# A change to a kernel

A Trainium2 kernel in Tile. Each change is traced through the code before it is run; then its result is given, and at the end why.

## The inputs

From the reference program:

~~~python
kernel_name = 'mk_conv_attn_hybrid_d4_conv_nchw96_c501c8'
~~~

The reference program's inputs, by name, type and shape:

~~~text
x: float32 [4, 96, 64, 64]
L0_conv_norm1_g: float32 [96]
L0_conv_norm1_b: float32 [96]
L0_conv_in_proj_w: float32 [384, 96]
L0_conv_in_proj_b: float32 [384]
L0_conv_conv_w: float32 [192, 1, 3, 3]
L0_conv_conv_b: float32 [192]
L0_conv_x_proj_w: float32 [4, 38, 192]
L0_conv_dt_projs_w: float32 [4, 192, 6]
L0_conv_dt_projs_b: float32 [4, 192]
L0_conv_A_logs: float32 [4, 192, 16]
L0_conv_Ds: float32 [4, 192]
L0_conv_out_norm_g: float32 [192]
L0_conv_out_norm_b: float32 [192]
L0_conv_out_proj_w: float32 [96, 192]
L0_conv_out_proj_b: float32 [96]
L0_conv_norm2_g: float32 [96]
L0_conv_norm2_b: float32 [96]
L0_conv_mlp_w1: float32 [384, 96]
L0_conv_mlp_b1: float32 [384]
L0_conv_mlp_w2: float32 [96, 384]
L0_conv_mlp_b2: float32 [96]
L1_conv_in_proj_w: float32 [192, 96]
L1_conv_conv_w: float32 [96, 1, 3, 3]
L1_conv_conv_b: float32 [96]
L1_conv_x_proj_w: float32 [2, 8, 96]
L1_conv_dt_proj_w: float32 [2, 96, 6]
L1_conv_dt_proj_b: float32 [2, 96]
L1_conv_A_logs: float32 [192, 1]
L1_conv_Ds: float32 [192]
L1_conv_out_norm_w: float32 [96]
L1_conv_out_norm_b: float32 [96]
L1_conv_out_proj_w: float32 [96, 96]
L1_conv_scale_w: float32 [1, 96, 1, 1]
L2_attn_w1: float32 [192, 96]
L2_attn_bn1_gamma: float32 [192]
L2_attn_bn1_beta: float32 [192]
L2_attn_bn1_mean: float32 [192]
L2_attn_bn1_var: float32 [192]
L2_attn_r: float32 [192, 192]
L2_attn_i: float32 [192, 192]
L2_attn_rb: float32 [192]
L2_attn_ib: float32 [192]
L2_attn_w2: float32 [96, 192]
L2_attn_bn2_gamma: float32 [96]
L2_attn_bn2_beta: float32 [96]
L2_attn_bn2_mean: float32 [96]
L2_attn_bn2_var: float32 [96]
L2_ffn_W1: float32 [384, 96]
L2_ffn_b1: float32 [384]
L2_ffn_W2: float32 [96, 384]
L2_ffn_b2: float32 [96]
L3_attn_Wqkv: float32 [96, 288]
L3_attn_bqkv: float32 [288]
L3_attn_Wff: float32 [96, 96]
L3_attn_bff: float32 [96]
L3_ffn_W1: float32 [384, 96]
L3_ffn_b1: float32 [384]
L3_ffn_W2: float32 [96, 384]
L3_ffn_b2: float32 [96]
~~~

## The kernel

This version passes the check below. Parts that the changes do not touch are left out, as marked.

~~~python
from contextlib import ExitStack
import numpy as np
import concourse.bass as bass
import concourse.tile as tile
from concourse import mybir
from concourse._compat import with_exitstack
F32 = mybir.dt.float32
F16 = mybir.dt.float16
E5M2 = mybir.dt.float8e5
AF = mybir.ActivationFunctionType
ALU = mybir.AluOpType
PSUM = bass.MemoryType.PSUM
DRAM = bass.MemoryType.DRAM
B, C, HH, WW = 4, 96, 64, 64
L = HH * WW
DI = 192
NS = 16
CH = 1024
HC = 512
NCH = L // CH
NG = L // HC
OVERLAP = False
FRONT_YIELDS, POST_YIELDS = 1, 1
LN_EXP = "natural_log_exp_and_others"
TABLES = {AF.Exp: LN_EXP, AF.Ln: LN_EXP}
OTHER = (AF.Silu, AF.Gelu)
_VECS = [
    ("g1", 1), ("b1", 1), ("bi", 4), ("cb", 2), ("Ds", 12), ("A", 96), ("ones", 1),
    ("og", 3), ("ob", 3), ("opb", 1), ("g2", 1), ("b2", 1), ("mb1", 3), ("mb2", 1),
# ... lines 30 to 36 left out
NVEC = _n
@with_exitstack
def tile_hybrid(ctx: ExitStack, tc: tile.TileContext, I: dict, out: bass.AP):
    nc = tc.nc
    mm = nc.tensor.matmul
    table = dict(now=None, load=None, before=[], users=[])
    order = mybir.DependencyInfo(mybir.DependencyClass.NoSync, mybir.DependencyReason.DATA)
    def act(o, i, func, **kw):
        want = TABLES.get(func, func if func in OTHER else None)
        if want is None:
            return nc.scalar.activation(o, i, func, **kw)
        if want != table["now"]:
            load = None
            if func in TABLES:
                load = nc.scalar.preload_act_table_set(want)
                for u in table["users"]:
                    tc.add_manual_dep(load.ins, u, order, reason="table")
            table.update(now=want, load=load, before=table["users"], users=[])
        r = nc.scalar.activation(o, i, func, **kw)
        if table["load"] is not None:
            tc.add_manual_dep(r.ins, table["load"].ins.name, order, reason="table")
        else:
            for u in table["before"]:
                tc.add_manual_dep(r.ins, u, order, reason="table")
        table["users"].append(r.ins.name)
        return r
    def pools(*specs):
        st = ExitStack()
        got = [st.enter_context(tc.tile_pool(**s)) for s in specs]
        return st, got
    def sb(name, bufs=1, **kw):
        return dict(name=name, bufs=bufs, **kw)
    def bg(name, bufs=1):
        return dict(name=name, bufs=bufs, side="right", reuse_waits="tile")
    def psum(name, bufs):
        return dict(name=name, bufs=bufs, space=PSUM)
    const = ctx.enter_context(tc.tile_pool(name="const", bufs=1))
    dram = ctx.enter_context(tc.tile_pool(name="dram", bufs=1, space=DRAM))
    def load_const(name, shape, src=None):
        t = const.tile(shape, F32, name=name)
        nc.sync.dma_start(t, I[src or name])
        return t
    vec = load_const("vec", [128, NVEC])
    cent = load_const("cent", [C, C])
    avg = load_const("avg", [C, C])
    avgy = load_const("avgy", [128, 128])
    sel4 = load_const("sel4", [128, 32])
    eps5 = const.tile([128, 1], F32, name="eps5")
    nc.vector.memset(eps5, 1e-5)
    one = const.tile([128, 1], F32, name="one")
    nc.vector.memset(one, 1.0)
    def V(name, rows=128, j=0, n=1):
        c, w = _COL[name]
        assert j + n <= w
        return vec[0:rows, c + j : c + j + n]
    negA = const.tile([128, 96], F32, name="negA")
    act(negA, V("A", n=96), AF.Exp)
    nc.vector.tensor_scalar_mul(negA, negA, -1.0)
    l1A = const.tile([128, 2], F32, name="l1A")
    act(l1A, V("l1A", n=2), AF.Exp)
    nc.vector.tensor_scalar_mul(l1A, l1A, -1.0)
    dsum = const.tile([128, 4], F32, name="dsum")
# ... lines 99 to 101 left out
    xi_d = [dram.tile([2, NG, DI, HC], F32, name=f"xi_d{b}") for b in range(B)]
    z_d = [dram.tile([NG, DI, HC], F32, name=f"z_d{b}") for b in range(B)]
    y_d = [dram.tile([128, 3, 2048], F32, name=f"y_d{b}") for b in range(B)]
    x1_d = [dram.tile([C, L], F32, name=f"x1_d{b}") for b in range(B)]
    t_d = [dram.tile([C, L], F32, name=f"t_d{b}") for b in range(B)]
    t2_d = [dram.tile([C, L], F32, name=f"t2_d{b}") for b in range(B)]
    f1_d = [dram.tile([64, 2, 64, DI], F32, name=f"f1_d{b}") for b in range(B)]
    g1_d = [dram.tile([2, 64, 64, DI], F32, name=f"g1_d{b}") for b in range(B)]
    bank_pool = [None]
    def bank():
        return bank_pool[0].tile([128, HC], F32, tag="bg", name="bg")
    def load_packed(t, src, c):
        for p in range(2):
            for hf in range(2):
                r = p * 64 + hf * 32
                v = src[2 * c + hf].rearrange("(j p d) t -> p d j t", j=3, p=2)
                nc.sync.dma_start(t[r : r + 32], v[p])
    def wt(pool, rows, name, cols=HC, **kw):
        return pool.tile([rows, cols], F32, tag=name, name=name, **kw)
    def rstd(pv, rows, wk):
        rs = wt(wk, rows, "rs")
        act(rs, pv[0:rows], AF.Ln, bias=eps5[0:rows])
        act(rs, rs, AF.Exp, scale=-0.5)
        return rs
    def variance(pc, wk):
        sq = wt(wk, C, "sq")
        act(sq, pc[0:C], AF.Square)
        pv = bank()
        mm(pv[0:C], lhsT=avg, rhs=sq, start=True, stop=True)
        return pv
    def norm(x, o, wk, **kw):
        pc = bank()
        mm(pc[0:C], lhsT=cent, rhs=x, start=True, stop=True)
        yield
        pv = variance(pc, wk)
        yield
        rs = rstd(pv, C, wk)
        nc.vector.tensor_tensor(o, pc[0:C], rs, ALU.mult, **kw)
    def front(b):
        stx, (px_,) = pools(bg("fx"))
        xp01 = px_.tile([128, 66, 66], F32, name="xp01")
        xp2 = px_.tile([128, 34, 66], F32, name="xp2")
        st, (wp, wk) = pools(bg("f1"), bg("f1w", 2))
        w_in = wp.tile([C, 384], F32, name="w_in")
        nc.sync.dma_start(w_in, I["w_inT"])
        pb = bank()
        for col, lo, m, r in ((0, 0, 128, 0), (1, 128, 64, 0), (1, 128, 64, 64), (2, 192, 128, 0), (3, 320, 64, 0), (3, 320, 64, 64)):
            mm(pb[r : r + m, col : col + 1], lhsT=w_in[:, lo : lo + m], rhs=V("b1", C), start=True, stop=True)
        bias = wp.tile([128, 4], F32, name="bias")
        nc.vector.tensor_add(bias, pb[:, 0:4], V("bi", n=4))
        nc.vector.tensor_scalar(w_in, w_in, V("g1", C), None, ALU.mult)
        for xp, n in ((xp01, 66), (xp2, 34)):
            nc.gpsimd.memset(xp[:, :, 0:1], 0.0)
# ... lines 155 to 160 left out
        for gp in range(4):
            x = wk.tile([C, 2, HC], F32, tag="x", name="x")
            nc.sync.dma_start(x, xv[:, gp])
            xn = wk.tile([C, 2, HC], F32, tag="xn", name="xn")
            yield
            for h in range(2):
                yield from norm(x[:, h], xn[:, h], wk)
            yield
            for h in range(2):
                g = gp + 4 * h
                pi = bank()
                mm(pi, lhsT=w_in[:, 0:128], rhs=xn[:, h], start=True, stop=True)
                act(
                    xp01[:, 1 + 8 * g : 9 + 8 * g, 1:65], pi.rearrange("p (h w) -> p h w", w=WW),
                    AF.Identity, bias=bias[:, 0:1],
                )
            yield
            pi = bank()
            for h in range(2):
                mm(pi[64 * h : 64 * h + 64], lhsT=w_in[:, 128:192], rhs=xn[:, h], start=True, stop=True)
            act(
                xp2[:, 1 + 8 * gp : 9 + 8 * gp, 1:65], pi.rearrange("p (h w) -> p h w", w=WW),
                AF.Identity, bias=bias[:, 1:2],
            )
            if gp in (0, 3):
                r, row, src = (0, 33, xn[:, 1, 0:64]) if gp == 0 else (64, 0, xn[:, 0, 448:512])
                pe = bank()
                mm(pe[r : r + 64, 0:64], lhsT=w_in[:, 128:192], rhs=src, start=True, stop=True)
                act(xp2[r : r + 64, row, 1:65], pe[r : r + 64, 0:64], AF.Identity, bias=bias[r : r + 64, 1:2])
            yield
            pz = [bank() for _ in range(3)]
            for h in range(2):
                mm(pz[h], lhsT=w_in[:, 192:320], rhs=xn[:, h], start=True, stop=True)
            for h in range(2):
                mm(pz[2][64 * h : 64 * h + 64], lhsT=w_in[:, 320:384], rhs=xn[:, h], start=True, stop=True)
            yield
            zs = []
            for i in range(3):
                z = wt(wk, 128, "z")
                act(z, pz[i], AF.Silu, bias=bias[:, 2 + i // 2 : 3 + i // 2])
                zs.append(z)
            for h in range(2):
                g = gp + 4 * h
                nc.sync.dma_start(z_d[b][g, 0:128], zs[h])
                nc.sync.dma_start(z_d[b][g, 128:192], zs[2][64 * h : 64 * h + 64])
            yield
        st.close()
        for part in range(2):
            rows = 64 if part == 0 else 32
            st, (wp, wk) = pools(bg(f"f2{part}"), bg(f"f2w{part}", 2))
            dg = wp.tile([128, 9, 128], F32, name="dg")
            nc.sync.dma_start(dg, I[("dg01", "dg2")[part]])
            xt = wp.tile([128, 64, rows], F32, name="xt")
            xp = (xp01, xp2)[part]
            for g in range(0, rows // 8, 2):
                pcs = []
                for i in range(2):
                    pc = bank()
                    for t in range(9):
                        kh, kw = divmod(t, 3)
                        r = 8 * (g + i) + kh
                        mm(
                            pc.rearrange("p (h w) -> p h w", w=WW), lhsT=dg[:, t, :],
                            rhs=xp[:, r : r + 8, kw : kw + 64], start=(t == 0), stop=(t == 8),
                        )
                        if t % 3 == 2:
                            yield
                    pcs.append(pc)
                for i in range(2):
                    q = g + i
                    xi = wt(wk, 128, "xi")
                    act(xi, pcs[i], AF.Silu, bias=V("cb", j=part))
                    if part == 0:
                        nc.sync.dma_start(xi_d[b][0, q, 0:128], xi)
                    else:
                        for h in range(2):
                            nc.sync.dma_start(xi_d[b][0, q + 4 * h, 128:192], xi[64 * h : 64 * h + 64])
# ... lines 238 to 241 left out
            if part == 0:
                v = xi_d[b][1, :, 0:128, :].rearrange("g d t -> d g t")
                xf = xt.rearrange("p (g w) h -> p g (w h)", g=NG)
                for i in range(2):
                    nc.sync.dma_start(v[:, 4 * i : 4 * i + 4], xf[:, 4 * i : 4 * i + 4])
            else:
                v = xi_d[b][1, :, 128:192, :].rearrange("g d (w h) -> d g w h", h=HH)
                for h in range(2):
# ... lines 250 to 253 left out
            yield
            st.close()
        stx.close()
    def scan_pools():
        return pools(
            sb("ck", 2), sb("ring", 5), sb("w", 6), sb("Y", 1),
            psum("hp", 2), psum("yp", 1), dict(name="sd", bufs=3, space=DRAM),
        )
    def scan(b, sp, tick):
        ck, ring, wk, yp_, ph, py_, dp = sp
        Y = yp_.tile([128, 3, 2048], F32, tag="Y", name="Y")
        state = None
        steps = []
        for k in range(4):
            for s in range(NCH):
                steps.append((k, s, NCH - 1 - s if k >= 2 else s))
        weights = {}
        def prelude(i):
            k, s, c = steps[i]
            if s == 0:
                xw = ck.tile([128, 3, 128], F32, tag="xw", name="xw")
                nc.sync.dma_start(xw, I["xw"][:, k])
                dtw = ck.tile([64, 3, 128], F32, tag="dtw", name="dtw")
                nc.sync.dma_start(dtw, I["dtw"][:, k])
                weights[k] = xw, dtw
            xw, dtw = weights[k]
            xi = ck.tile([128, 3, HC], F32, tag="xi", name="xi")
            load_packed(xi, xi_d[b][k % 2], c)
            d = dict(xi=xi)
            made[i] = d
            yield
            px = bank()
            for j in range(3):
                mm(px, lhsT=xw[:, j, :], rhs=xi[:, j, :], start=(j == 0), stop=(j == 2))
            xd = ck.tile([128, HC], F32, tag="xd", name="xd")
            act(xd, px, AF.Identity, bias=V("ones"))
            bc = dp.tile([32, 2, HC], F32, tag="bc", name="bc")
            for hf in range(2):
                nc.sync.dma_start(bc[:, hf], xd[64 + 32 * hf : 96 + 32 * hf])
            d["bc"] = bc.rearrange("n f t -> n (f t)")
            yield
            dtu = ck.tile([128, 2, 3, HC], F32, tag="dtu", name="dtu", bufs=1)
            rl = ck.tile([128, 3, HC], F32, tag="rl", name="rl", bufs=1)
            for j in range(3):
                pd = bank()
                mm(pd, lhsT=dtw[:, j, :], rhs=xd[0:64], start=True, stop=True)
                act(dtu[:, 0, j], pd, AF.Abs)
                act(rl[:, j], pd, AF.Relu)
                yield
            act(dtu[:, 0], dtu[:, 0], AF.Exp, scale=-1.0)
            yield
            act(dtu[:, 0], dtu[:, 0], AF.Ln, bias=one)
            nc.gpsimd.tensor_add(dtu[:, 0], dtu[:, 0], rl)
            yield
            nc.gpsimd.tensor_mul(dtu[:, 1], dtu[:, 0], xi)
            dd = dp.tile([2, 3, 2, 32, 2, HC], F32, tag="dd", name="dd")
# ... lines 310 to 317 left out
        def load_du(i, m):
            j, p = divmod(m, 2)
            res = []
            for t, tag in ((0, "dt"), (1, "u")):
                x = ck.tile([128, CH], F32, tag=tag, name=tag)
                src = made[i]["dd"][t, j, p].rearrange("d f t -> d (f t)")
                nc.sync.dma_start(x, src.unsqueeze(1).to_broadcast([32, 4, CH]))
                res.append(x)
            made[i][m] = res
        def load_bc(i, q):
            src = made[i]["bc"]
            for t, tag in ((0, "bb"), (1, "cc")):
                x = ring.tile([128, CH], F32, tag=tag, name=tag)
                r = t * NS + 4 * q
                nc.sync.dma_start(x, src[r : r + 4].unsqueeze(0).to_broadcast([32, 4, CH]))
                made[i][tag, q] = x
        made = {}
        gens = {}
        def advance(i):
            if i < len(steps):
                if i not in gens:
                    gens[i] = prelude(i)
                next(gens[i], None)
        for _ in range(12):
            advance(0)
# ... lines 343 to 345 left out
        for i, (k, s, c) in enumerate(steps):
            rev, col = k >= 2, k % 2 == 1
            d = made[i]
            if s == 0:
                state = ck.tile([128, 24], F32, tag="state", name="state")
            py = None
            for m in range(6):
                j, p = divmod(m, 2)
                if p == 0:
                    py = py_.tile([128, HC], F32, tag="py", name="py")
# ... lines 356 to 360 left out
                for q in range(4):
                    n = m * 4 + q
                    h = ph.tile([128, CH], F32, tag="h", name="h")
                    act(h, dt, AF.Exp, scale=negA[:, k * 24 + n : k * 24 + n + 1])
                    w = wk.tile([128, CH], F32, tag="w", name="w")
# ... lines 366 to 402 left out
    def tail(b, stats):
        st, (wp, wk) = pools(bg("ta"), bg("tw", 2))
        wo = wp.tile([128, 2, 3, C], F32, name="wo")
        nc.sync.dma_start(wo, I["wo"])
        m1 = wp.tile([C, 384], F32, name="m1")
        nc.sync.dma_start(m1, I["mlp1T"])
        m2 = wp.tile([128, 3, C], F32, name="m2")
        nc.sync.dma_start(m2, I["mlp2T"])
        pb = bank()
        for f in range(3):
            mm(pb[:, f : f + 1], lhsT=m1[:, f * 128 : f * 128 + 128], rhs=V("b2", C), start=True, stop=True)
        bias = wp.tile([128, 3], F32, name="bias")
        nc.vector.tensor_add(bias, pb[:, 0:3], V("mb1", n=3))
        nc.vector.tensor_scalar(m1, m1, V("g2", C), None, ALU.mult)
        for c in range(4):
            y = wp.tile([128, 3, HC], F32, tag="y", name="y")
            nc.sync.dma_start(y, y_d[b][:, :, c * HC : (c + 1) * HC])
            z = wp.tile([128, 3, HC], F32, tag="z", name="z")
# ... lines 421 to 425 left out
            yc = wp.tile([128, 3, HC], F32, tag="yc", name="yc")
# ... lines 427 to 434 left out
            for j in range(3):
                nc.vector.scalar_tensor_tensor(yc[:, j], yc[:, j], V("og", j=j), rs, ALU.mult, ALU.mult)
                nc.vector.scalar_tensor_tensor(yc[:, j], yc[:, j], V("ob", j=j), z[:, j], ALU.add, ALU.mult)
                yield
            for hf in range(2):
                g = 2 * c + hf
                s = slice(g * HC, (g + 1) * HC)
                x = wt(wk, C, "x")
                nc.sync.dma_start(x, I["x"][b][:, s])
                po = bank()
                for j in range(3):
                    mm(po[0:C], lhsT=wo[:, hf, j], rhs=yc[:, j], start=(j == 0), stop=(j == 2))
                nc.vector.scalar_tensor_tensor(x, po[0:C], V("opb", C), x, ALU.add, ALU.add)
                yield
                hn = wt(wk, C, "hn")
                yield from norm(x, hn, wk)
                yield
                phs = []
                for f in range(3):
                    ph = bank()
                    mm(ph, lhsT=m1[:, f * 128 : f * 128 + 128], rhs=hn, start=True, stop=True)
                    phs.append(ph)
                yield
                hid = wp.tile([128, 3, HC], F32, tag="hid", name="hid")
                for f in range(3):
                    act(hid[:, f], phs[f], AF.Gelu, bias=bias[:, f : f + 1])
                yield
                po = bank()
                for f in range(3):
                    mm(po[0:C], lhsT=m2[:, f], rhs=hid[:, f], start=(f == 0), stop=(f == 2))
                nc.vector.scalar_tensor_tensor(x, po[0:C], V("mb2", C), x, ALU.add, ALU.add)
                nc.sync.dma_start(x1_d[b][:, s], x)
                nc.vector.bn_stats(stats[:, g, :], x)
                yield
        st.close()
    def l1(b, stats, pp):
        gavg = pp.tile([C, C], F32, name="gavg")
        nc.sync.dma_start(gavg, I["c_gavg"])
        w_in = pp.tile([C, DI], F32, name="l1w")
        nc.sync.dma_start(w_in, I["l1_inT"])
        mv = pp.tile([C, 2], F32, name="mv")
        nc.vector.bn_aggr(mv, stats)
        pg = bank()
        mm(pg[0:C, 0:1], lhsT=gavg, rhs=mv[:, 0:1], start=True, stop=True)
        gm = pp.tile([C, 4], F32, name="gm")
# ... lines 480 to 485 left out
        mm(pv[0:C, 0:1], lhsT=gavg, rhs=gm[:, 2:3], start=True, stop=True)
        act(gm[:, 3:4], pv[0:C, 0:1], AF.Ln, bias=eps5[0:C])
        act(gm[:, 3:4], gm[:, 3:4], AF.Exp, scale=-0.5)
        nc.vector.tensor_scalar(w_in, w_in, gm[:, 3:4], None, ALU.mult)
        pb = bank()
        for i in range(2):
            mm(pb[0:C, i : i + 1], lhsT=w_in[:, i * C : (i + 1) * C], rhs=gm[:, 0:1], start=True, stop=True)
        bias = pp.tile([C, 2], F32, name="l1bias")
        nc.vector.tensor_scalar_mul(bias, pb[0:C, 0:2], -1.0)
        yield
        stu, (pu,) = pools(bg("l1u"))
        u = pu.tile([C + 1, L], F32, name="u")
        nc.gpsimd.memset(u[C : C + 1], 1.0)
        st, (wp, wk) = pools(bg("l1c"), bg("l1cw", 3))
        xp = wp.tile([C, 66, 66], F32, name="xp")
        dg = wp.tile([C, 9, C], F32, name="dg")
# ... lines 502 to 506 left out
        for g in range(NG):
            x = wt(wk, C, "x")
            nc.sync.dma_start(x, x1_d[b][:, g * HC : (g + 1) * HC])
            pi = bank()
# ... lines 511 to 516 left out
        for g in range(0, NG, 2):
# ... lines 518 to 530 left out
            for i in range(2):
                q = g + i
                act(u[0:C, q * HC : (q + 1) * HC], pcs[i][0:C], AF.Silu, bias=V("l1cb", C))
            yield
        st.close()
        st, (wp, wk) = pools(bg("l1s"), bg("l1sw", 2))
        yf = wp.tile([C, L], F32, name="yf")
        w_out = wp.tile([C, C], F32, name="w_out")
        nc.sync.dma_start(w_out, I["l1_outT"])
        xr = wp.tile([6, 2, C], F32, name="xr")
        nc.sync.dma_start(xr, I["l1_xr"])
        dr = wp.tile([6, 2, C], F32, name="dr")
        nc.sync.dma_start(dr, I["l1_dr"])
        xbc = wp.tile([C, 2, 2], F32, name="xbc")
        nc.sync.dma_start(xbc, I["l1_xbc"])
        dtc = wp.tile([C + 1, 2, C], F32, name="dtc")
# ... lines 547 to 551 left out
        bcw = wp.tile([C, 2, 2, C], F32, name="bcw")
# ... lines 553 to 555 left out
        centd = wp.tile([C, C], F32, name="centd")
        nc.vector.tensor_scalar(centd, cent, dsum[0:C, 3:4], None, ALU.mult)
        yield
        hprev = None
        for k in range(2):
            for i in range(NG):
                g = NG - 1 - i if k else i
                s = slice(g * HC, (g + 1) * HC)
                pd = bank()
                mm(pd[0:C], lhsT=dtc[:, k], rhs=u[:, s], start=True, stop=True)
                a = wt(wk, C, "a")
                act(a, pd[0:C], AF.Abs)
                act(a, a, AF.Exp, scale=-1.0)
                act(a, a, AF.Ln, bias=one[0:C])
                dt = wt(wk, C, "dt")
                nc.vector.scalar_tensor_tensor(dt, pd[0:C], 0.0, a, ALU.max, ALU.add)
                yield
                act(a, dt, AF.Exp, scale=l1A[0:C, k : k + 1])
                nc.gpsimd.tensor_mul(dt, dt, u[0:C, s])
                pbb = bank()
                mm(pbb[0:C], lhsT=bcw[:, k, 0], rhs=u[0:C, s], start=True, stop=True)
                nc.vector.tensor_mul(dt, dt, pbb[0:C])
                yield
                h = wt(wk, C, "h")
                if k:
                    first = hprev[:, 0:1] if i else 0.0
                    nc.vector.tensor_tensor_scan(h[:, ::-1], a[:, ::-1], dt[:, ::-1], first, ALU.mult, ALU.add)
                else:
                    first = hprev[:, HC - 1 : HC] if i else 0.0
                    nc.vector.tensor_tensor_scan(h, a, dt, first, ALU.mult, ALU.add)
                hprev = h
                pcc = bank()
                mm(pcc[0:C], lhsT=bcw[:, k, 1], rhs=u[0:C, s], start=True, stop=True)
                if k == 0:
                    nc.vector.tensor_mul(yf[:, s], h, pcc[0:C])
                    yield
                    continue
                yb = wt(wk, C, "yb")
                nc.vector.tensor_mul(yb, h, pcc[0:C])
                yield
                x = wt(wk, C, "x")
                nc.sync.dma_start(x, x1_d[b][:, s])
                pz = bank()
                mm(pz[0:C], lhsT=w_in[:, C : 2 * C], rhs=x, start=True, stop=True)
                pc = bank()
                mm(pc[0:C], lhsT=centd, rhs=u[0:C, s], start=True, stop=False)
                mm(pc[0:C], lhsT=cent, rhs=yf[:, s], start=False, stop=False)
                mm(pc[0:C], lhsT=cent, rhs=yb, start=False, stop=True)
                yield
                z = wt(wk, C, "z")
                act(z, pz[0:C], AF.Silu, bias=bias[:, 1:2])
                yield
                pv = variance(pc, wk)
                yield
                rs = rstd(pv, C, wk)
                nc.vector.scalar_tensor_tensor(rs, pc[0:C], V("l1og", C), rs, ALU.mult, ALU.mult)
                nc.vector.scalar_tensor_tensor(z, rs, V("l1ob", C), z, ALU.add, ALU.mult)
                yield
                po = bank()
                mm(po[0:C], lhsT=w_out, rhs=z, start=True, stop=True)
                nc.vector.scalar_tensor_tensor(x, po[0:C], V("l1sc", C), x, ALU.mult, ALU.add)
                nc.sync.dma_start(t_d[b][:, s], x)
                yield
        st.close()
        stu.close()
    def l2_front(b):
        st, (wp, wk) = pools(bg("l2f"), bg("l2fw", 2))
        stb, (wb,) = pools(bg("l2fb"))
        w1 = wp.tile([C + 1, DI], F32, name="w1")
        nc.sync.dma_start(w1[0:C], I["l2_w1T"])
        bn = wb.tile([C + 1, 4, DI], F32, name="bn")
        nc.sync.dma_start(bn, I["bn1"].partition_broadcast(C + 1))
        sc = wb.tile([C + 1, DI], F32, name="sc")
        act(sc, bn[:, 3, :], AF.Ln, bias=eps5[0 : C + 1])
        act(sc, sc, AF.Exp, scale=-0.5)
        nc.vector.tensor_mul(sc, sc, bn[:, 0, :])
        nc.vector.tensor_mul(w1[0:C], w1[0:C], sc[0:C])
        nc.vector.tensor_mul(bn[:, 2, :], bn[:, 2, :], sc)
        nc.vector.tensor_sub(w1[C : C + 1], bn[C : C + 1, 1, :], bn[C : C + 1, 2, :])
        stb.close()
        rij = wp.tile([128, 1, DI], F32, name="rij")
        nc.sync.dma_start(rij[0:64, 0, :], I["l2_rd"].partition_broadcast(64))
        nc.sync.dma_start(rij[64:128, 0, :], I["l2_id"].partition_broadcast(64))
        mf1 = wp.tile([128, 128], F32, name="mf1")
        nc.sync.dma_start(mf1, I["c_mf1"])
        xa = wp.tile([C + 1, L], F32, name="xa")
        nc.gpsimd.memset(xa[C : C + 1], 1.0)
        yield
        for i in range(NG):
            g = NG - 1 - i
            s = slice(g * HC, (g + 1) * HC)
            x = wt(wk, C, "x")
            nc.sync.dma_start(x, t_d[b][:, s])
            yield from norm(x, xa[0:C, s], wk)
            yield
        for q in range(8):
            hs = wk.tile([128, 8, DI], F32, tag="hs", name="hs")
# ... lines 653 to 668 left out
            fo = wk.tile([128, 8, DI], F32, tag="fo", name="fo")
# ... lines 670 to 679 left out
    def l2_middle(b):
        st, (wp, wk) = pools(bg("l2m"), bg("l2mw", 2))
        sel = wp.tile([2, 128], F32, name="sel")
        nc.sync.dma_start(sel, I["c_sel"])
        rib = wp.tile([2, 2, DI], F32, name="rib")
# ... lines 685 to 687 left out
        for kq in range(16):
            wf = wk.tile([128, 4, 128], F32, tag="wf", name="wf")
            nc.sync.dma_start(wf, I["c_wf"][kq])
            wi = wk.tile([128, 4, 128], F32, tag="wi", name="wi")
            nc.sync.dma_start(wi, I["c_wi"][kq])
            a = wk.tile([128, 4, DI], F32, tag="a", name="a")
            nc.sync.dma_start(a, f1_d[b][4 * kq : 4 * kq + 4].rearrange("k r n c -> (r n) k c"))
            o = wk.tile([128, 4, DI], F32, tag="o", name="o")
            yield
            for h in range(2):
# ... lines 698 to 702 left out
                g = wk.tile([128, 2 * DI], F32, tag="g", name="g")
# ... lines 704 to 713 left out
            for ri in range(2):
                nc.sync.dma_start(
                    g1_d[b][ri, 4 * kq : 4 * kq + 4].rearrange("k n c -> n k c"), o[ri * 64 : ri * 64 + 64]
                )
        st.close()
    ffw = {}
    def ffn_weights(lay):
        w1 = const.tile([C, 384], E5M2, name=f"fw1{lay}")
        w2 = const.tile([128, 3, C], E5M2, name=f"fw2{lay}")
        bf = const.tile([128, 4], F32, name=f"fbf{lay}")
        st, (wp,) = pools(bg(f"fw{lay}"))
        t1 = wp.tile([C, 384], F32, name="t1")
        nc.sync.dma_start(t1, I[f"f{lay}_w1T"])
        nc.vector.tensor_copy(w1, t1, saturate=False)
        t2 = wp.tile([128, 3, C], F32, name="t2")
        nc.sync.dma_start(t2, I[f"f{lay}_w2T"])
        nc.vector.tensor_copy(w2, t2, saturate=False)
        bq = wp.tile([128, 4], E5M2, name="bq")
        nc.vector.tensor_copy(bq[:, 0:3], V(f"f{lay}b1", n=3), saturate=False)
        nc.vector.tensor_copy(bq[:, 3:4], V(f"f{lay}b2"), saturate=False)
        nc.vector.tensor_copy(bf, bq)
        st.close()
        ffw[lay] = w1, w2, bf
    def ffn(t, lay, wk):
        w1, w2, bf = ffw[lay]
        xq = wk.tile([C, HC], E5M2, tag="xq", name="xq")
        yield from norm(t, xq, wk, saturate=False)
        yield
        h1 = wk.tile([128, 3, HC], F16, tag="h1", name="h1", bufs=1)
        for f in range(3):
            ph = bank()
            mm(ph, lhsT=w1[:, f * 128 : f * 128 + 128], rhs=xq, start=True, stop=True)
            nc.scalar.copy(h1[:, f], ph)
        yield
        for f in range(3):
            nc.vector.tensor_scalar(h1[:, f], h1[:, f], bf[:, f : f + 1], 0.0, ALU.add, ALU.max)
        hq = wk.tile([128, 3, HC], E5M2, tag="hq", name="hq", bufs=1)
        nc.vector.tensor_copy(hq, h1, saturate=False)
        yield
        po = bank()
        for f in range(3):
            mm(po[0:C], lhsT=w2[:, f], rhs=hq[:, f], start=(f == 0), stop=(f == 2))
        o1 = wk.tile([C, HC], F16, tag="o1", name="o1")
        nc.scalar.copy(o1, po[0:C])
        yield
        o2 = wk.tile([C, HC], F16, tag="o2", name="o2")
        nc.vector.tensor_scalar(o2, o1, bf[0:C, 3:4], None, ALU.add)
        nc.vector.tensor_add(t, t, o2)
    def back(b):
        st, (wp, wk) = pools(bg("l2b"), bg("l2bw", 2))
        y0 = wp.tile([C + 1, L], F32, name="y0")
        y1 = wp.tile([C, L], F32, name="y1")
        nc.gpsimd.memset(y0[C : C + 1], 1.0)
        w2 = wp.tile([C, 2, C], F32, name="w2")
        nc.sync.dma_start(w2, I["l2_w2T"])
        vb = wp.tile([C, 4], F32, name="vb")
        mi2 = wp.tile([128, 64], F32, name="mi2")
        nc.sync.dma_start(mi2, I["c_mi2"])
        stb, (wb,) = pools(bg("l2bb"))
        var = wb.tile([C, 1, C], F32, name="var")
        nc.sync.dma_start(var[:, 0, :], I["bn2"][3].partition_broadcast(C))
        gam = wb.tile([C, 1, C], F32, name="gam")
        nc.sync.dma_start(gam[:, 0, :], I["bn2"][0].partition_broadcast(C))
        act(var, var, AF.Ln, bias=eps5[0:C])
        act(var, var, AF.Exp, scale=-0.5)
        nc.vector.tensor_mul(var, var, gam)
        nc.vector.tensor_mul(w2, w2, var.to_broadcast([C, 2, C]))
        act(vb[:, 0:1], V("bn2", C, 3), AF.Ln, bias=eps5[0:C])
        act(vb[:, 0:1], vb[:, 0:1], AF.Exp, scale=-0.5)
        nc.vector.tensor_mul(vb[:, 0:1], vb[:, 0:1], V("bn2", C, 0))
        nc.vector.tensor_mul(vb[:, 0:1], vb[:, 0:1], V("bn2", C, 2))
        nc.vector.tensor_sub(vb[:, 1:2], V("bn2", C, 1), vb[:, 0:1])
        stb.close()
        wqt = wp.tile([C, C + 1], F32, name="wqt")
        nc.sync.dma_start(wqt, I["l3_wqT"])
        wkv = wp.tile([C + 1, 2 * C], F32, name="wkv")
        nc.sync.dma_start(wkv, I["l3_wkv"])
        wff = wp.tile([C, C], F32, name="wff")
        nc.sync.dma_start(wff, I["l3_wff"])
        mask = wp.tile([C, C], F32, name="mask")
        nc.sync.dma_start(mask, I["c_mask"])
        yield
        for q in range(16):
            gt = wk.tile([128, 4, DI], F32, tag="gt", name="gt")
            nc.sync.dma_start(gt, g1_d[b][:, :, q * 4 : q * 4 + 4, :].rearrange("r k n c -> (r k) n c"))
            py = bank()
            pv = py.rearrange("p (j n a) -> p j n a", j=2, a=64)
            for j in range(2):
                for m in range(4):
                    mm(pv[0:C, j, m], lhsT=gt[:, m, j * C : (j + 1) * C], rhs=mi2, start=True, stop=True)
            for j, y in enumerate((y0, y1)):
                o = y[0:C].rearrange("p (a n) -> p a n", n=64)[:, :, q * 4 : q * 4 + 4]
                nc.scalar.copy(o, pv[0:C, j].rearrange("p n a -> p a n"))
            yield
        kvacc = wp.tile([C, C], F32, name="kvacc")
        for g in range(NG):
            s = slice(g * HC, (g + 1) * HC)
            t = wt(wk, C, "t")
            nc.sync.dma_start(t, t_d[b][:, s])
            po = bank()
            mm(po[0:C], lhsT=w2[:, 0], rhs=y0[0:C, s], start=True, stop=False)
            mm(po[0:C], lhsT=w2[:, 1], rhs=y1[:, s], start=False, stop=True)
            nc.vector.scalar_tensor_tensor(t, po[0:C], vb[:, 1:2], t, ALU.add, ALU.add)
            yield
            yield from ffn(t, 2, wk)
# ... lines 819 to 823 left out
            skv = wk.tile([128, 4, 2 * C], F32, tag="skv", name="skv", bufs=1)
            for h in range(2):
                pkv = bank()
                for j in range(2):
                    o = g * HC + (2 * h + j) * 128
                    mm(pkv[:, j * 2 * C : (j + 1) * 2 * C], lhsT=xa[:, o : o + 128], rhs=wkv, start=True, stop=True)
                nc.scalar.copy(skv[:, 2 * h : 2 * h + 2], pkv[:, 0 : 4 * C].rearrange("p (j c) -> p j c", c=2 * C))
            yield
            kv = bank()
            for j in range(4):
                mm(kv[0:C, 0:C], lhsT=skv[:, j, C : 2 * C], rhs=skv[:, j, 0:C], start=(j == 0), stop=(j == 3))
            if g == 0:
                nc.vector.tensor_copy(kvacc, kv[0:C, 0:C])
            else:
                nc.vector.tensor_add(kvacc, kvacc, kv[0:C, 0:C])
            yield
        nc.vector.tensor_mul(kvacc, kvacc, mask)
        pp = bank()
        mm(pp[0:C, 0:C], lhsT=kvacc, rhs=wff, start=True, stop=True)
        pa = wp.tile([C, C], F32, name="pa")
        nc.scalar.copy(pa, pp[0:C, 0:C])
        pp = bank()
        mm(pp[0 : C + 1, 0:C], lhsT=wqt, rhs=pa, start=True, stop=True)
        m2 = wp.tile([C + 1, C], F32, name="m2")
        nc.scalar.copy(m2, pp[0 : C + 1, 0:C])
        yield
        for g in range(NG):
            s = slice(g * HC, (g + 1) * HC)
            t = wt(wk, C, "t")
            nc.sync.dma_start(t, t2_d[b][:, s])
            po = bank()
            mm(po[0:C], lhsT=m2, rhs=y0[:, s], start=True, stop=True)
            nc.vector.scalar_tensor_tensor(t, po[0:C], V("l3bff", C), t, ALU.add, ALU.add)
            yield
            yield from ffn(t, 3, wk)
            nc.sync.dma_start(out[b, :, s], t)
            yield
        st.close()
    def post(b):
        st, (pp,) = pools(bg("post"))
        stats = pp.tile([C, NG, 6], F32, name="stats")
        yield from tail(b, stats)
        yield from l1(b, stats, pp)
        st.close()
        yield from l2_front(b)
        yield from l2_middle(b)
        yield from back(b)
    def drain(gen, banks):
        st, (bk,) = pools(psum("bk", banks))
        bank_pool[0] = bk
        n = sum(1 for _ in gen)
        st.close()
        return n
    for lay in (2, 3):
        ffn_weights(lay)
    for b in range(B):
        n1 = drain(front(b), 8)
        st, sp = scan_pools()
        stp, (bk,) = pools(psum("bk", 3))
        bank_pool[0] = bk
        scan(b, sp, lambda: None)
        stp.close()
        st.close()
        n2 = drain(post(b), 8)
    print("yields", n1, n2)
def _constants():
    f = np.float32
    n = np.arange(64)
    def rot(theta, sign):
        c, s = np.cos(theta), sign * np.sin(theta)
        return np.concatenate([np.concatenate([c, s], 1), np.concatenate([-s, c], 1)], 0)
    t64 = 2 * np.pi * (np.outer(n, n) % 64) / 64
    mf1 = rot(t64, -1) / 8
    wf = np.empty((64, 128, 128))
    wi = np.empty((64, 128, 128))
    for k1 in range(64):
        th = 2 * np.pi * (np.outer(n, k1 + 64 * n) % 4096) / 4096
        wf[k1] = rot(th, -1) / 8
        wi[k1] = rot(th.T, 1) / 8
    wf, wi = (w.reshape(16, 4, 128, 128).transpose(0, 2, 1, 3) for w in (wf, wi))
    mi2 = rot(t64, 1)[:, 0:64] / 8
    sel = np.repeat(np.eye(2), 64, axis=1)
    mask = np.kron(np.eye(6), np.full((16, 16), 0.25))
    gavg = np.kron(np.eye(32), np.full((3, 3), 1 / 3))
    avgy = np.kron(np.ones((2, 2)), np.kron(np.eye(2), np.full((32, 32), 1 / DI)))
    got = dict(
        c_mf1=mf1, c_wf=wf, c_wi=wi, c_mi2=mi2, c_sel=sel, c_mask=mask, c_gavg=gavg,
        cent=np.eye(C) - 1 / C, avg=np.full((C, C), 1 / C), avgy=avgy,
        sel4=np.repeat(np.eye(32), 4, axis=0),
    )
    return {k: np.ascontiguousarray(v, dtype=f) for k, v in got.items()}
def _layout(a):
    vec = np.zeros((128, NVEC), np.float32)
    def put(name, v, row=0, col=0):
        c, w = _COL[name]
        v = np.asarray(v)
        v = v.reshape(v.shape[0], -1)
        vec[row : row + v.shape[0], c + col : c + col + v.shape[1]] = v
    def packed(v):
        v = np.asarray(v).reshape(3, 2, 1, 32, -1)
        v = np.broadcast_to(v, (3, 2, 2, 32, v.shape[-1]))
        return v.transpose(1, 2, 3, 0, 4).reshape(128, -1)
    def diag(w):
        n = w.shape[0]
        d = np.zeros((n, 9, n), np.float32)
        d[np.arange(n), :, np.arange(n)] = w
        return d
    p = {k[8:]: np.asarray(v) for k, v in a.items() if k.startswith("L0_conv_")}
    put("g1", p["norm1_g"]); put("b1", p["norm1_b"])
# ... lines 933 to 994 left out
def kernel(**inputs):
# ... lines 996 to 999 left out
    for name, v in _layout(inputs).items():
        arrays[f"in_{name}"] = v
        aps[name] = nc.dram_tensor(f"in_{name}", v.shape, mybir.dt.from_np(v.dtype), kind="ExternalInput").ap()
    out = nc.dram_tensor("out_0", (B, C, L), F32, kind="ExternalOutput").ap()
# ... lines 1004 to 1008 left out
~~~

## The check

Each version is built for the chip and then run in the instruction-level simulator with its race detector on. The run must end, and the outputs must be finite and agree with the reference within bounds. A version can fail by a data race, a semaphore race, a deadlock, NaN or inf, wrong values, a read of memory that it has not written, or a refusal by the build. The simulator fills memory that was never written with NaN and refuses most reads of bytes that still belong to an earlier tile. Tile gives a tile its slot at its first write; tiles of one tag take their slots in the order in which the code first writes them, while other ready work may be reordered; a deadlock over slots is found when the kernel is built.

## Change 1, to the kernel above

~~~diff
--- before.py
+++ after.py
@@ -19,8 +19,7 @@
 HC = 512
 NCH = L // CH
 NG = L // HC
-OVERLAP = False
-FRONT_YIELDS, POST_YIELDS = 1, 1
+FRONT_YIELDS, POST_YIELDS = 84, 538
 LN_EXP = "natural_log_exp_and_others"
 TABLES = {AF.Exp: LN_EXP, AF.Ln: LN_EXP}
 OTHER = (AF.Silu, AF.Gelu)
@@ -871,21 +870,39 @@
     def drain(gen, banks):
         st, (bk,) = pools(psum("bk", banks))
         bank_pool[0] = bk
-        n = sum(1 for _ in gen)
+        for _ in gen:
+            pass
         st.close()
-        return n
+    def background(gens, total, units):
+        todo = [0.0, 0]
+        def tick():
+            todo[0] += total / units
+            while todo[1] < todo[0] and gens:
+                todo[1] += 1
+                if next(gens[0], StopIteration) is StopIteration:
+                    gens.pop(0)
+        return tick
     for lay in (2, 3):
         ffn_weights(lay)
+    drain(front(0), 8)
+    st, sp = scan_pools()
+    stp, (bk,) = pools(psum("bk", 3))
+    bank_pool[0] = bk
     for b in range(B):
-        n1 = drain(front(b), 8)
-        st, sp = scan_pools()
-        stp, (bk,) = pools(psum("bk", 3))
-        bank_pool[0] = bk
-        scan(b, sp, lambda: None)
-        stp.close()
-        st.close()
-        n2 = drain(post(b), 8)
-    print("yields", n1, n2)
+        gens, total = [], 2
+        if b + 1 < B:
+            gens.append(front(b + 1))
+            total += FRONT_YIELDS
+        if b > 0:
+            gens.append(post(b - 1))
+            total += POST_YIELDS
+        scan(b, sp, background(gens, total, 384))
+        for g in gens:
+            for _ in g:
+                pass
+    stp.close()
+    st.close()
+    drain(post(B - 1), 8)
 def _constants():
     f = np.float32
     n = np.arange(64)
~~~

### Trace

1. The diff, hunk by hunk.
   - Constants: `OVERLAP` goes; `FRONT_YIELDS, POST_YIELDS` become 84, 538.
   - `drain`: no count is returned.
   - `background`: new, a tick closure over a list of generators.
   - Main loop: `front(0)` is drained with 8 banks. The scan pools and a 3-bank `bk` pool then stay open over all four scans. During `scan(b)`, ticks run `front(b+1)` and then `post(b-1)`. Leftovers are exhausted, and `post(3)` is drained with 8 banks.

2. Does any name dangle? `OVERLAP` has no printed user, and `n1, n2` disappear together with the print. The generators yield None, so `next(gens[0], StopIteration) is StopIteration` is true only at exhaustion, and the pop then happens. The leftover loop does not change the list it walks.

3. Does 84 agree with `front`? Each gp yields 1 (x) + 4 (two norms) + 1 + 1 (pi) + 1 (xp2) + 1 (pz) + 1 = 10, so 40 in all. The convolution has 4 + 2 pair iterations. Each has 6 yields from `t % 3 == 2`, plus apparently one in the omitted lines: 42. Two closing yields make 84. Units are 4*4*6*4 = 384, the number of q trips. A wrong constant would change the pace at which the background work is traced, or move work into the leftover loop; the order of the data does not hang on it.

4. PSUM banks. `h` is [128,1024] F32 = 4096 B = 2 banks, times 2 bufs = 4. `py` takes 1 and `bk` takes 3, 8 in total. `drain(front(0), 8)` closes its pool before the scan pools open, and both scan-side pools close before `drain(post(3), 8)`. This fits exactly.

5. Who writes the DRAM data first? `scan(0)` reads `xi_d[0]`, traced by the drained front. `scan(1)` reads `xi_d[1]`, whose writes all come from `front(1)` during `scan(0)` or its leftover loop. `post(0)` starts during `scan(1)`, after all of `scan(0)`, so `y_d[0]` is traced. `z_d[b]`, `x1_d[b]`, `t_d[b]` and the rest are separate per b. The middle trip b=2 runs front(3) and post(1); the last, b=3, runs post(2) only. These are Tile tensors, so read-after-write is tracked. No read precedes its write.

6. Pool nesting. A generator body opens its pools from its first `next` on, all through `bg(...)` with `side="right"`. `front(b+1)` sits first in the list and closes `stx` before `post(b-1)` opens "post". The scan pools lie on the other side and open none per scan in the printed lines. The right side therefore stays last-in, first-out. `Y` has one slot across scans; the next `Y` waits for the old tile's release, and that tile's readers do not need the new one.

7. SBUF space now matters, since scan and background pools coexist.
   - `ck`: 2*(1536+1536+6144+2048+4096+4096+96) + 12288 + 6144 = 57,536 B.
   - `ring`: 5*8192 = 40,960. `w`: 6*4096 = 24,576. `Y`: 24,576.
   - Together 147,648 B, and constants add about 4 KiB, giving roughly 148 KiB.
   - Front: xp01 17,424, xp2 8,976, w_in 1,536, the bias tile, and 2*(4096+4096+2048*3) = 28,672, about 55 KiB. The sum is near 204 KiB.
   - `l1`, second part: u 16 KiB, yf 16 KiB, weights about 4.7 KiB, eight 2 KiB tags times 2 = 32 KiB, post pool about 1.5 KiB, so about 70 KiB. The sum is near 218 KiB.
   - `back`: y0 and y1 32 KiB, rotating 23 KiB, h1/hq/skv 7.5 KiB, weights about 4 KiB. The sum is near 215 KiB.

8. Does 218 KiB fit? The Trainium skill's SBUF page gives 224 KiB active, and about 208 KiB once the 16 KiB software-DMA descriptor scratch is reserved. Every printed DMA is on `nc.sync`, which that page's account of HWDGE says needs no such ring. Whether the scratch is reduced would be set where `nc` is made, and those lines of `kernel` are left out. The sum lies under 224 and over 208, so this place stays open.

9. Bank slots with table ordering. `front` fills `pz` with all three banks, yields, and only then reads them with Silu. `prelude` may allocate `px` or `pd` in between. `px` is released by Identity and `pd` by Abs and Relu, none of which enters the table order, so later ready work can proceed: `act(z, pz[0], Silu)` does not depend on `px`.

10. Can the cycle close through the table? Silu takes an order edge from earlier Exp/Ln users. `act(dtu[:, 0], ..., Exp)` depends on the third `pd`. If both that `pd` and that Exp are traced between pz and Silu, then pd waits for pz, pz for Silu, Silu for Exp and Exp for pd. They lie in two successive advances.

11. Numbers for b=0: the rate is 86/384 = 0.224 per tick. The pz calls are nexts 9, 19, 29 and 39, at ticks 36, 81, 126 and 170; Silu follows at ticks 41, 85, 130 and 175. Within a 24-unit step the windows are 12-17, 9-13, 6-10 and 2-7. Where `advance(i+1)` falls inside the q loop is in the omitted lines of `scan`. Window 9-13 could hold both advances at one per two units, or miss the first by one unit. This place is not decided.

12. At b=1 and b=2 the rate is 624/384 = 1.625, so at least one background step runs per tick. At b=3 it is 540/384 = 1.41. The three-bank holds of `pz` there and of `phs` before Gelu span at most one tick gap, too short for two advances unless both fall in one unit. Other holds are at most two banks over a yield, such as norm's `pc`/`pv`, `pcs`, and `l1`'s `pz`/`pc` and `pc`/`pv`. The third bank keeps circulating.

13. Correction to step 9: Identity, Abs and Relu do stand outside the table, but the third `pd` still feeds a table user. Only step 10's pattern matters.

14. Operands: no new compute instruction is added, so engine and memory legality is unchanged. Bank sharing between generators and scan is through Tile tiles, hence ordered, and no manual semaphore exists in the printed code.

15. Weighing: data order, PSUM count, pool nesting and yield counts all close. Two risks remain, both behind omitted lines: the space total against the DMA scratch, which the build would meet first, and the pz/Silu cycle in `scan(0)`. The printed sizes sum to just under the full 224 KiB, and the banks to exactly 8. The riskiest new access is `px` or `pd` taking a bank while `pz` is held; it closes by the table-free reads `act(xd, px, AF.Identity...)` and `act(rl[:, j], pd, AF.Relu)` except in the one pattern above. The forecast is a pass, with moderate confidence.

Verdict before the run: it passes the check (chance of passing: 62 in 100).

### Result

The version was refused by the build.

~~~text
ValueError: Not enough space for pool "l1sw" with 32 kb per partition, max_allocated=0 in MemoryType.SB. There was 21.875 kb per partition left
  Pool allocated at kernel.py:64
  line 1022, in kernel: tile_hybrid(tc, aps, out)
~~~

## Trying a fix

Steps 7 and 8 found it: `l1sw` asks 32 KiB, 21.875 remain. The same sum overfills `back`. One slot suffices for rotating tiles whose last use precedes their successor; only `h` needs two, for `hprev`. That cuts `l1sw` to 18 KiB and leaves the scan pools alone.

~~~diff
--- before.py
+++ after.py
@@ -533,5 +533,5 @@
             yield
         st.close()
-        st, (wp, wk) = pools(bg("l1s"), bg("l1sw", 2))
+        st, (wp, wk) = pools(bg("l1s"), bg("l1sw", 1))
         yf = wp.tile([C, L], F32, name="yf")
         w_out = wp.tile([C, C], F32, name="w_out")
@@ -576,5 +576,5 @@
                 nc.vector.tensor_mul(dt, dt, pbb[0:C])
                 yield
-                h = wt(wk, C, "h")
+                h = wt(wk, C, "h", bufs=2)
                 if k:
                     first = hprev[:, 0:1] if i else 0.0
@@ -760,5 +760,5 @@
         nc.vector.tensor_add(t, t, o2)
     def back(b):
-        st, (wp, wk) = pools(bg("l2b"), bg("l2bw", 2))
+        st, (wp, wk) = pools(bg("l2b"), bg("l2bw", 1))
         y0 = wp.tile([C + 1, L], F32, name="y0")
         y1 = wp.tile([C, L], F32, name="y1")
~~~

`l1sw` takes seven tags of 2 KiB plus two slots of `h`, 18 KiB against 21.875. About 59.8 KiB is free for all background pools; `back` falls from near 66.6 to 55 KiB. `l2_front` comes to about 57.8 KiB with its inner pool, so a further tag in its left-out lines could overflow. The cycle of steps 10 and 11 stays a second risk. A pass is more likely than not. Chance of passing: 66 in 100.

The patched version deadlocked.

~~~text
DeadlockException: Deadlock detected!
Tile xw_4316 (needed by I-4317, InstDMACopy from kernel.py::274) is waiting for a slot of tag 'xw' (without tag= or offset=, a tile's tag is its name) of pool 'ck' (bufs=2); all of that tag's slots are held by xw_1746, xw_3039.
Tile dtw_4318 (needed by I-4319, InstDMACopy from kernel.py::276) is waiting for a slot of tag 'dtw' (without tag= or offset=, a tile's tag is its name) of pool 'ck' (bufs=2); all of that tag's slots are held by dtw_1748, dtw_3041.
Tile bg_2442 (needed by I-2443, InstMatmult from kernel.py::298) is waiting for a slot of tag 'bg' (without tag= or offset=, a tile's tag is its name) of pool 'bk' (bufs=3); all of that tag's slots are held by bg_2426, bg_2427, bg_2428.
[cut]
~~~

### A second try, on top of the first

The space refusal is gone; the deadlock that it hid now shows, the one left open in steps 10 and 11. The message is cut, but `bg_2442`, needed at line 298, is a `pd` of `prelude`, and the three consecutive holders `bg_2426` to `bg_2428` are most likely one `pz` list of `front`. `pd` waits for a bank, the banks for Silu, Silu through its table edge for an Exp traced during the `yield`, and that Exp for `pd`. The `xw` and `dtw` waits are probably consequences. Ticks in `scan(0)` set it off. This repair lets no scan work be traced while all three banks wait for a table user. Dropping that `yield` does this without a ninth bank; `phs` before Gelu has the same slip. The yield counts become 80 and 530.

~~~diff
--- before.py
+++ after.py
@@ -20,5 +20,5 @@
 NCH = L // CH
 NG = L // HC
-FRONT_YIELDS, POST_YIELDS = 84, 538
+FRONT_YIELDS, POST_YIELDS = 80, 530
 LN_EXP = "natural_log_exp_and_others"
 TABLES = {AF.Exp: LN_EXP, AF.Ln: LN_EXP}
@@ -193,5 +193,4 @@
             for h in range(2):
                 mm(pz[2][64 * h : 64 * h + 64], lhsT=w_in[:, 320:384], rhs=xn[:, h], start=True, stop=True)
-            yield
             zs = []
             for i in range(3):
@@ -454,5 +453,4 @@
                     mm(ph, lhsT=m1[:, f * 128 : f * 128 + 128], rhs=hn, start=True, stop=True)
                     phs.append(ph)
-                yield
                 hid = wp.tile([128, 3, HC], F32, tag="hid", name="hid")
                 for f in range(3):
~~~

Silu and Gelu are now traced directly after the matmuls that fill three banks, so their order edges reach only Exp and Ln users whose banks were requested earlier. Every other printed hold over a `yield` takes at most two banks, which leaves one circulating. The SBUF totals do not change. A three-bank hold, or a similar hold of another tag, in left-out lines remains the risk, so a pass is likely but not certain. Chance of passing: 77 in 100.

The patched version passed the check.

The passing run bears out both repairs together: the space refusal and the deadlock are gone, though the patched version was not run on a chip. The patch cures the faults. It gives up double buffering in `l1sw`, except `h`, and in `l2bw`, and the scan work between the matmuls and Silu or Gelu. No run tested the `back` or `phs` hunk alone. The tries' account of which Exp is traced in the `pz` window rests on left-out lines.

## Why change 1 failed

Pools open at the same time must fit together in what a partition leaves after the DMA scratch. The rule comes from the first message, the limit of about 208 KiB from the Trainium skill's SBUF page. Before the change `st.close()` freed the scan pools before `drain(post(b), 8)`.

The second rule: the slots of a tag must not all be held by tiles whose release waits, by data, slots or an order edge from `act`, for a further tile of that tag. Before, `front` and `post` were drained with eight banks and no scan work was traced inside their yields. The second message and the passing run bear this out.

On a chip. The build refuses this version, so no program exists and nothing reaches a chip.

The trace in hindsight. Step 7 added the sizes rightly: about 218 KiB for `l1` and 215 for `back`. Step 8 went wrong. It cited about 208 KiB usable, then argued that DMAs on `nc.sync` need no descriptor ring, and left the place open because the sum "lies under 224 and over 208". No printed line gives the 16 KiB scratch back, and the page's size table subtracts it, so both sums already failed. Step 15 then measured against "just under the full 224 KiB" and forecast a pass, although it had noted that the build would meet this place first.

Steps 10 and 11 had the possible deadlock right and left it undecided. Once the space was mended, the next run deadlocked. Dropping the `yield` before Silu would have closed that place without knowing the omitted lines.

To carry over. When a change keeps one phase's pools open while another phase's pools are opened, add both at the deepest nesting and compare the sum with the roughly 208 KiB per partition left after the DMA scratch, not with 224 KiB, even if every printed DMA is on the sync queue. Where both phases share a tag, let neither hold all its slots over a point at which the other's work is traced, if the release of those slots can come to wait for work that needs a further slot of that tag.
